# Re-laid slot-index tables and a gate path moved off the Vector engine, in the routing step before the expert FFN

A Trainium2 kernel in raw Bass, reviewed for correctness before it was run.

## The reference

~~~python
import numpy as np
import jax
import jax.numpy as jnp
def _softmax(x, axis=-1):
    return jax.nn.softmax(x, axis=axis)
def _gelu(x):
    return jax.nn.gelu(x, approximate=True)
def _silu(x):
    return jax.nn.silu(x)
def _sigmoid(x):
    return jax.nn.sigmoid(x)
def _layernorm(x, axis=-1, eps=1e-05):
    m = jnp.mean(x, axis=axis, keepdims=True)
    v = jnp.var(x, axis=axis, keepdims=True)
    return (x - m) / jnp.sqrt(v + eps)
def _scatter_add(tgt, idx, src, axis=0):
    return tgt.at[idx].add(src)
def _segment_sum(src, seg, n):
    return jax.ops.segment_sum(src, seg, n)
kernel_name = 'mk_xattn_ffn_d1_seqx_r4_236a9b'
def setup_inputs(seed: int=0):
    np.random.seed(seed)
    _w = jnp.asarray
    def _rec_inputs():
        import jax
        import jax.numpy as jnp
        _rk = jax.random.key(seed)
        x = -0.0002928 + 1 * jax.random.normal(jax.random.fold_in(_rk, 1), (2, 1024, 256), jnp.float32)
        _lenS = 1024 - jax.random.randint(jax.random.fold_in(_rk, 7), (2,), 0, max(1, 1024 // 4) + 1, jnp.int32)
        _lenS2 = 154 - jax.random.randint(jax.random.fold_in(_rk, 8), (2,), 0, max(1, 154 // 4) + 1, jnp.int32)
        _ctx_1024P = jax.random.normal(jax.random.fold_in(_rk, 11), (2, 16, 256), jnp.float32)
        _ctx_1024c = jax.random.dirichlet(jax.random.fold_in(_rk, 511), 0.3 * jnp.ones((16,), jnp.float32), (2, 154))
        _ctx_1024t = jnp.einsum('bsk,bkd->bsd', _ctx_1024c, _ctx_1024P)
        _ctx_1024t = _ctx_1024t * jax.lax.rsqrt(jnp.mean(jnp.square(_ctx_1024t)) + 1e-12) * 0.953939
        ctx_1024 = 0.000227908 + 0.99994 * (_ctx_1024t + 0.3 * jax.random.normal(jax.random.fold_in(_rk, 611), (2, 154, 256), jnp.float32))
        return (x, ctx_1024)
    x, ctx_1024 = _rec_inputs()
    def _L0_xattn_setup():
        import jax, jax.numpy as jnp
        import numpy as np
        HEADS = 16
        key = jax.random.key(seed)
        ks = jax.random.split(key, 6)
        b, n, m, dim = (2, 512, 128, 256)
        s = dim ** (-0.5)
        return {'x': jax.random.normal(ks[0], (b, n, dim), jnp.float32), 'mem': jax.random.normal(ks[1], (b, m, dim), jnp.float32), 'Wq': jax.random.normal(ks[2], (dim, dim), jnp.float32) * s, 'Wkv': jax.random.normal(ks[3], (dim, 2 * dim), jnp.float32) * s, 'Wout': jax.random.normal(ks[4], (dim, dim), jnp.float32) * s, 'bout': jnp.zeros((dim,), jnp.float32)}
    _L0_xattn_all = _L0_xattn_setup()
    _L0_xattn_in = {k: v for k, v in _L0_xattn_all.items() if k in ('Wq', 'Wkv', 'Wout', 'bout')}
    del _L0_xattn_all
    def _L0_ffn_setup():
        import jax, jax.numpy as jnp
        import numpy as np
        key = jax.random.key(seed)
        k0, k1, k2, k3 = jax.random.split(key, 4)
        B, S, D, F, E = (8, 512, 256, 512, 8)
        x = jax.random.normal(k0, (B, S, D), dtype=jnp.float32)
        Wg = jax.random.normal(k1, (D, E), dtype=jnp.float32) * 0.02
        W1 = jax.random.normal(k2, (E, D, F), dtype=jnp.float32) * 0.02
        W2 = jax.random.normal(k3, (E, F, D), dtype=jnp.float32) * 0.02
        return {'x': x, 'Wg': Wg, 'W1': W1, 'W2': W2}
    _L0_ffn_all = _L0_ffn_setup()
    _L0_ffn_in = {k: v for k, v in _L0_ffn_all.items() if k in ('Wg', 'W1', 'W2')}
    del _L0_ffn_all
    return {'x': x, 'ctx_1024': ctx_1024, 'L0_xattn_Wq': _L0_xattn_in['Wq'], 'L0_xattn_Wkv': _L0_xattn_in['Wkv'], 'L0_xattn_Wout': _L0_xattn_in['Wout'], 'L0_xattn_bout': _L0_xattn_in['bout'], 'L0_ffn_Wg': _L0_ffn_in['Wg'], 'L0_ffn_W1': _L0_ffn_in['W1'], 'L0_ffn_W2': _L0_ffn_in['W2']}
def reference(x, ctx_1024, L0_xattn_Wq, L0_xattn_Wkv, L0_xattn_Wout, L0_xattn_bout, L0_ffn_Wg, L0_ffn_W1, L0_ffn_W2):
    import jax
    import jax.numpy as jnp
    def _L0_xattn_ref(x, mem, Wq, Wkv, Wout, bout):
        import jax, jax.numpy as jnp
        import numpy as np
        HEADS = 16
        b, n, dim = x.shape
        h = HEADS
        d = dim // h
        scale = d ** (-0.5)
        mem_len = mem.shape[1]
        q = x @ Wq
        xc = jnp.concatenate((mem, x), axis=1)
        kv = xc @ Wkv
        k, v = jnp.split(kv, 2, axis=-1)
        def to_heads(t):
            bb, nn, _ = t.shape
            return t.reshape(bb, nn, h, d).transpose(0, 2, 1, 3)
        q, k, v = (to_heads(q), to_heads(k), to_heads(v))
        dots = jnp.einsum('bhid,bhjd->bhij', q, k) * scale
        j = dots.shape[-1]
        i_idx = jnp.arange(n)[:, None]
        j_idx = jnp.arange(j)[None, :]
        mask = j_idx > i_idx + mem_len
        dots = jnp.where(mask[None, None], -jnp.inf, dots)
        attn = jax.nn.softmax(dots, axis=-1)
        out = jnp.einsum('bhij,bhjd->bhid', attn, v)
        out = out.transpose(0, 2, 1, 3).reshape(b, n, dim)
        return out @ Wout + bout
    def _L0_ffn_ref(x, Wg, W1, W2):
        import jax, jax.numpy as jnp
        import numpy as np
        B, S, D = x.shape
        E = Wg.shape[1]
        T = B * S
        cap = max(1, T // E)
        xt = x.reshape(T, D)
        logits = xt @ Wg
        probs = jax.nn.softmax(logits, axis=-1)
        pT = probs.T
        _, top_idx = jax.lax.top_k(pT, cap)
        sel = jnp.zeros((E, T), dtype=bool).at[jnp.arange(E)[:, None], top_idx].set(True)
        masked = jnp.where(sel, pT, -jnp.inf)
        assigned = sel.any(axis=0)
        tok2exp = jnp.where(assigned, jnp.argmax(masked, axis=0), jnp.argmax(pT, axis=0))
        weights = jnp.take_along_axis(probs, tok2exp[:, None], axis=1)[:, 0]
        out = jnp.zeros_like(xt)
        for e in range(E):
            gate = jnp.where(tok2exp == e, weights, 0.0)
            h = jax.nn.gelu(xt @ W1[e], approximate=False) @ W2[e]
            out = out + gate[:, None] * h
        return out.reshape(B, S, D)
    x = x + _L0_xattn_ref(_layernorm(x, axis=-1), ctx_1024, L0_xattn_Wq, L0_xattn_Wkv, L0_xattn_Wout, L0_xattn_bout)
    x = x + _L0_ffn_ref(_layernorm(x, axis=-1), L0_ffn_Wg, L0_ffn_W1, L0_ffn_W2)
    return x
_drawn_inputs = setup_inputs
def setup_inputs(seed=0):
    import zlib
    import numpy as np
    out = dict(_drawn_inputs(seed))
    spreads = {'L0_xattn_bout': (0.0, 0.1)}
    factors = {'L0_ffn_Wg': 4.095, 'L0_ffn_W1': 3.907, 'L0_ffn_W2': 3.83}
    for name, (base, spread) in spreads.items():
        noise = np.random.default_rng([zlib.crc32(name.encode()), seed]).standard_normal(out[name].shape)
        drawn = base * np.exp(spread * noise) if base else spread * noise
        out[name] = jnp.asarray(drawn.astype(out[name].dtype))
    for name, factor in factors.items():
        out[name] = (out[name] * factor).astype(out[name].dtype)
    return out
~~~

## The kernel before

This version passed the check below.

Parts that the change does not touch are left out, as marked.

~~~python
from contextlib import ExitStack
import concourse.bass as bass
from concourse import mybir
F32 = mybir.dt.float32
BF16 = mybir.dt.bfloat16
I32 = mybir.dt.int32
U32 = mybir.dt.uint32
U16 = mybir.dt.uint16
ALU = mybir.AluOpType
ACT = mybir.ActivationFunctionType
AX = mybir.AxisListType
P = 128
NB = 2
S = 1024
M = 154
D = 256
KT = D // P
H = 16
HD = D // H
NG = 4
GH = H // NG
J = M + S
JT = -(-J // P)
JP = JT * P
QT = S // P
T = NB * S
TT = T // P
E = 8
F = 512
FT = F // P
CAP = T // E
NS = (T + E * (P - 1)) // P + 1
SCALE = float(HD) ** -0.5
EPS = 1e-5
NPROD = 6
QPART = [0, 0, 1, 1, 0, 2]
KPART = [0, 1, 0, 1, 2, 0]
NPIECES = 10
NREM = 3
NSQ = 6
SCALE_CUTS = 4
XW = 2 * D
RING = 4
XRING = 6
NST = 3
NS = -(-NS // RING) * RING
NS_MOST = (T // P + E // 2) // RING * RING
RUN = 4
KROWS = NPROD * HD
SROWS = KROWS + 2
VC = 32
SAFE = 70.0
NEG = -1.0e30
def first_query(t):
    return max(0, t * P - M)
STEP_TILES = [[0], [5, 6], [4, 7], [3, 8, 9], [1], [2]]
assert sorted(sum(STEP_TILES, [])) == list(range(JT))
STEPS = []
# ... lines 59 to 65 left out
NSTEP = len(STEPS)
# ... lines 67 to 74 left out
NPIECE = sum(len(max_pieces(qt)) for qt in range(QT))
# ... lines 76 to 86 left out
VALUE_PIECES = [halves(sorted(((t, a, z, c0 - q0) for (t, q0, c0) in step for (a, z) in split_at_bank(q0, S)),
                              key=lambda p: -p[1])) for step in STEPS]
LAST = NB * NG - 1
SHORT = JT - 1
SHORT_KEYS = J - SHORT * P
assert SHORT_KEYS <= 32 and GH == 4 and any(len(tiles) > 1 and tiles[-1] == SHORT for tiles in STEP_TILES)
NARROW = STEP_TILES.index([1])
def xattn_ffn(nc, x, ctx, Wq, Wkv, Wout, bout, Wg, W1, W2, out, rows_d, qd, kd, sums_d, recs_d, force_shift=False):
    es = ExitStack()
    with es:
        def sb(name, shape, dt=F32):
            return es.enter_context(nc.sbuf_tensor(name, shape, dt))
        def sem(name):
            return es.enter_context(nc.semaphore(name))
# ... lines 101 to 106 left out
        VN = NB * JT * D
        v_all = wts[:, E * KT * F + E * FT * D - VN:].rearrange("p (b t n) -> p b t n", b=NB, t=JT)
        E_EARLY = (E * FT * D - VN) // (FT * D)
# ... lines 110 to 189 left out
        ps = es.enter_context(nc.psum_tensor("ps", [P, 4096], F32))
# ... lines 191 to 284 left out
        tot_there = sem("tot_there")
        tot_done = sem("tot_done")
        n_ready = sem("n_ready")
        route_made = sem("route_made")
        size_done = sem("size_done")
        rank_ready = sem("rank_ready")
        of_tile_done = sem("of_tile_done")
        tile_v_done = sem("tile_v_done")
        row_v_done = sem("row_v_done")
        gate_v_done = sem("gate_v_done")
        gates_ready = sem("gates_ready")
        texp_done = sem("texp_done")
        tile_made = sem("tile_made")
        slots_ready = sem("slots_ready")
        idx_done = sem("idx_done")
        index_there = sem("index_there")
        fx_ready = sem("fx_ready")
        fx_done = sem("fx_done")
        fh_ready = sem("fh_ready")
# ... lines 304 to 308 left out
        def jobs_of(b):
# ... lines 310 to 313 left out
            return q, k, v, flip
        q0, k0, v0, flip0 = jobs_of(0)
        q1, k1, v1, flip1 = jobs_of(1)
        JOBS = ([("c", 0), ("c", 1), k0[0][0], k0[1][0]] + flip0[0] + [k1[0][0], k1[1][0],
                q0[0][0], v0[0], k0[0][1], ("s", 0), ("w", 0)] + flip0[1]
                + [v0[1], q0[0][1], k0[0][2], q0[1][0], k0[1][1], v0[2], q0[1][1], ("g", 0), k0[1][2], v0[3]] + flip1[0]
                + [v0[4], ("l", 0), q1[0][0]] + flip1[1]
                + [k1[0][1], ("m", 0), q1[1][0], ("n", 0), q1[0][1], k1[1][1], k1[0][2], v1[0], ("o", 0), q1[1][1], ("l", 1),
                   k1[1][2], v1[1], ("m", 1), v1[2], v1[3], v1[4], ("n", 1), ("o", 1)])
        NBK = 8
# ... lines 324 to 328 left out
        QK = [n for n, j in enumerate(JOBS) if j[0] in "qk"]
        TR = [n for n, j in enumerate(JOBS) if j[0] in "tc"]
        def pieces_until(b, m):
            return 1 + max(i for i, jn in enumerate(QK) if JOBS[jn][1] == b and JOBS[jn][2] <= m)
        VJ = [n for n, j in enumerate(JOBS) if j[0] == "v"]
        PER_HALF = 5
        PER_B = PER_HALF * KT
# ... lines 336 to 338 left out
        assert sorted(n2_col(i) for i in range(len(QK))) == list(range(len(QK)))
        def stores(slot, n):
            return len([i for i in range(n) if i % NPIECES == slot])
        work_at = [0]
        def work(n):
            a = mid[:, work_at[0]:work_at[0] + n]
            work_at[0] += n
            assert work_at[0] <= NB * NG * S
            return a
        of_tile = work(TT * NS // 2).bitcast(BF16).rearrange("p (n t) -> p n t", t=TT)
        token_v = work(2 * TT * NS // 2).bitcast(BF16).rearrange("p (c n t) -> p c n t", c=2, t=TT)
        gate_v = work(TT * 3 * NS // 2).bitcast(BF16).rearrange("p (t c n) -> p t c n", t=TT, c=3)
        in_tile = [work(RUN * P // 2).bitcast(BF16).rearrange("p (c i) -> p c i", i=RUN) for _ in range(TT // RUN)]
        xT_sb = [work(D) for _ in range(2)]
        hT_sb = [work(F) for _ in range(2)]
        y_sb = [work(D) for _ in range(RING)]
        xs_sb = [work(XW) for _ in range(XRING)]
        WTILES = list(range(QT)) + [12, 13, 14, 15, 8, 9, 10, 11]
        WBANK = [0, 1, 2, 3, 1, 7, 2, 3] + [1, 7, 2, 3] * 2
        BACK = [0, 6]
        HC = GH * HD
# ... lines 360 to 362 left out
        TE = TT * E
# ... lines 364 to 372 left out
        r_one = rwork(0, P)
        r_int = rwork(0, P).bitcast(I32)
        r_low = rwork(0, P)
        r_key = [rwork(0, P) for _ in range(2)]
# ... lines 377 to 393 left out
        r_nt = rwork(1, E)
        r_end = rwork(1, E)
        r_pos = rwork(1, TT)
        r_up = rwork(1, TT)
        r_lo = rwork(1, TT // 2).bitcast(BF16)
        r_gint = rwork(1, TT).bitcast(I32)
        r_gate = rwork(1, TT)
        r_gs = rwork(1, TT * 3 // 2).bitcast(BF16).rearrange("p (c t) -> p c t", t=TT)
        r_mark = rwork(1, NS)
        r_tilev = rwork(1, TT // 2).bitcast(BF16)
        fcol_n = flat[:, QT * D:QT * D + RUN * P // 2].bitcast(BF16).rearrange("p (c i) -> p c i", i=RUN)
        none_v = flat[:, QT * D + RUN * P // 2:QT * D + RUN * P // 2 + NS].bitcast(BF16)
        r_tx = rwork(2, NS * E)
        lower_e = rwork(2, P // 2).bitcast(BF16)
        ident_2 = rwork(2, P // 2).bitcast(BF16)
        slot_tok = sb("slot_tok", [P, NS], U32)
        slot_gate = sb("slot_gate", [P, NS])
        more = sb("more", [P, 1], I32)
        r_texp = sb("r_texp", [P, NS], I32)
        LOW = 14
        WEIGHTS = [[float(1 << sh) for sh in range(14, -1, -2)], [float(1 << sh) / (2 << LOW) for sh in range(LOW - 2, -1, -2)]]
        UPPER = len(WEIGHTS[0])
        ROUNDS = UPPER + len(WEIGHTS[1])
        r_cmp = [flat[:, FT * D * 6 + i * P:FT * D * 6 + (i + 1) * P] for i in range(2 * UPPER)]
        TO_TILES = float(3 << 29)
        APART = 4096.0
# ... lines 420 to 437 left out
        def _(sp):
# ... lines 439 to 456 left out
            for i in range(2):
                sp.dma_start(k_st[i][KROWS:SROWS, :, :].rearrange("p h n -> p (h n)").rearrange("p (a n) -> p a n", n=P),
                             ones_b[0:SROWS - KROWS, None, :].broadcast_to([SROWS - KROWS, GH * JP // P, P])).then_inc(ones_rows, 16)
                sp.dma_start(q_st[i][KROWS:SROWS, :, :].rearrange("p h n -> p (h n)").rearrange("p (a n) -> p a n", n=P),
                             zeros_b[0:SROWS - KROWS, None, :].broadcast_to([SROWS - KROWS, GH * S // P, P])).then_inc(ones_rows, 16)
            def store_pieces(i0, i1):
                for i in range(i0, i1):
# ... lines 464 to 557 left out
        def _(pool):
# ... lines 559 to 597 left out
            for i in range(len(QK)):
# ... lines 599 to 602 left out
                nc.gpsimd.tensor_tensor(piece[:, i % NPIECES, 2, 0:w], rem[:, i % NREM, 0:w],
                                        piece[:, i % NPIECES, 1, 0:w], ALU.subtract).then_inc(low_done, 1)
            pool.wait_ge(low_done, len(QK))
            pool.wait_ge(vcopy_done, len(VJ) // 2)
            for pa in range(2):
                load_v(pa, 0, 0)
            pool.wait_ge(vcopy_done, len(VJ))
            def scale(g):
                b, k, at = g // NG, g % NG // 2, GH * HD * (g % 2)
                pool.wait_ge(v_in, min(g + 4, 2 * NG))
# ... lines 613 to 621 left out
            for g in range(2 * NG - 1):
# ... lines 623 to 625 left out
                if g > 0:
                    scale(g - 1)
            scale(2 * NG - 2)
            pool.wait_ge(pv_done, 2 * NG * NSTEP + 2)
            nc.gpsimd.memset(r_one, 1.0).then_inc(route_made, 1)
            nc.gpsimd.memset(r_keep, 1.0).then_inc(route_made, 1)
            nc.gpsimd.memset(r_ind[:, 0:TT], 0.0).then_inc(route_made, 1)
            nc.gpsimd.tensor_tensor(lower_e, before[:, :], prev_e[:, :], ALU.subtract).then_inc(route_made, 1)
            nc.gpsimd.memset(none_v[:, 0:NS], float(T // P)).then_inc(route_made, 1)
            nc.gpsimd.memset(none_v[:, NS:], 0.0).then_inc(route_made, 1)
            nc.gpsimd.tensor_scalar(ident_2, ident_b[:, :], 2.0, None, ALU.mult).then_inc(route_made, 1)
            nc.gpsimd.tensor_scalar(fcol_n, fcol[:, :, None].broadcast_to([P, P, RUN]), -1.0, None, ALU.mult).then_inc(route_made, 1)
            nc.gpsimd.tensor_scalar(r_mark, fcol[:, 0:NS], float(P), TO_TILES, ALU.mult, ALU.add).then_inc(route_made, 1)
            nc.gpsimd.tensor_scalar(r_tilev, fcol[:, 0:TT], float(P), float(T), ALU.mult, ALU.subtract).then_inc(route_made, 1)
            pool.wait_ge(route_made, 10)
            nc.gpsimd.memset(r_keep.rearrange("p (t e) -> p t e", e=E)[:, :, 0:1], 0.0).then_inc(route_made, 1)
            nc.gpsimd.tensor_scalar(lower_e, lower_e, 1.0 / TT, None, ALU.mult).then_inc(route_made, 1)
            for half in range(2):
                pool.wait_ge(cand_made, 1 + UPPER * half)
                for n, w in enumerate(WEIGHTS[half]):
                    if n + 1 < UPPER:
                        for j in range(1, 3):
                            nc.gpsimd.tensor_scalar(r_cmp[2 * n + j - 1], r_key[half], 1.0 / w, (3 - j) / 4.0, ALU.mult,
                                                    ALU.add).then_inc(cmp_made, 1)
            pool.wait_ge(idx_done, 1)
            pool.wait_ge(rows_sent, 16 * 2 * (TT // 4))
            def take(k):
                pool.sem_inc(index_there, 1)
                pool.indirect_dma_start(xs_sb[k % XRING], None, rows_d[:, :], bass.IndirectOffsetOnAxis(slot_tok[:, k:k + 1], 0),
                                        bounds_check=T - 1, oob_is_err=False).then_inc(xs_in[k % XRING], 16)
            out_rows = out.rearrange("b s d -> (b s) d")
            def give(k):
                pool.wait_ge(fy_done, k + 1 + 2)
                pool.sem_inc(index_there, 1)
                pool.indirect_dma_start(out_rows, bass.IndirectOffsetOnAxis(slot_tok[:, k:k + 1], 0), y_sb[k % RING], None,
                                        bounds_check=T - 1, oob_is_err=False).then_inc(sent[k % RING], 16)
            for k in range(XRING):
                take(k)
# ... lines 664 to 676 left out
        def _(act):
# ... lines 678 to 693 left out
            for jn, job in enumerate(JOBS):
# ... lines 695 to 698 left out
                if job[0] == "t":
                    q4, k = job[2], job[3]
                    nc.scalar.copy(xcT[:, b, k, M + 512 * q4:M + 512 * q4 + 512], bk).then_inc(tr_done, 1)
                    nt += 1
                    if nt == KT:
                        root(1)
                elif job[0] == "w":
                    nc.scalar.copy(woT, bk.rearrange("p (k n) -> p k n", k=KT)).then_inc(woT_done, 1)
                elif job[0] == "l":
                    nc.scalar.copy(lxT, bk[:, 0:S // 4]).then_inc(lxT_done, 1)
                elif job[0] == "c":
                    nc.scalar.copy(xcT[:, b, :, 0:M], bk[:, 0:KT * M].rearrange("p (k n) -> p k n", k=KT)).then_inc(tr_done, 1)
                elif job[0] == "v":
                    nc.scalar.copy(v_all[:, b, job[2]:job[2] + 2, :], bk.rearrange("p (t n) -> p t n", t=2)).then_inc(vcopy_done, 1)
                else:
                    w, sl = job[4], nqk % NPIECES
                    if nqk >= NPIECES:
                        act.wait_ge(qk_out[sl], 16 * (nqk // NPIECES))
                    nc.scalar.copy(piece[:, sl, 0, 0:w], bk[:, 0:w]).then_inc(hi_done, 1)
                if part_due is not None:
                    square(part_due)
# ... lines 720 to 729 left out
            def exps(g0):
                for s in range(NSTEP):
                    c0 = STEPS[s][0][2]
                    c1 = STEPS[s][-1][2] + S - STEPS[s][-1][1]
                    for r in range(GH):
# ... lines 735 to 738 left out
                        nc.scalar.activation(pbuf[:, s % 2, r, c0:end], st_ps[(s * GH + r) % NST][:, c0:end], ACT.Exp,
                                             scale=SCALE).then_inc(exp_done, 1)
            for g in range(2 * NG):
                exps(g)
            def take_raw(n, half):
# ... lines 744 to 747 left out
                else:
                    act.wait_ge(pv_done, 2 * NG * NSTEP + 2)
                nc.scalar.copy(raw[:, 512 * half:512 * half + 512], o_ps[:, 512 * half:512 * half + 512]).then_inc(last_raw, 1)
            def take_back(n, half):
                act.wait_ge(back_ready, n + 1)
                nc.scalar.copy(pk[GH * HD:P, 1, 1, 512 * half:512 * half + 512],
                               bank(BACK[half])[GH * HD:P, :]).then_inc(back_done, 1)
            def normal(t):
                nc.scalar.activation((xn2a if t < QT else xn2b)[:, t % QT, :], xres[:, t, :], ACT.Identity,
                                     bias=shift2[:, t:t + 1], scale=rstd[:, t:t + 1]).then_inc(xn2s_done, 1)
            take_raw(0, 1)
            take_raw(1, 0)
# ... lines 760 to 773 left out
            def compare(i):
                half, n = i // UPPER, i % UPPER
                act.wait_ge(cand_made, i + 1)
                nc.scalar.activation(r_side, r_key[half], ACT.Sign, scale=-1.0 / (WEIGHTS[half][n - 1] if n else 1.0),
                                     bias=cand[:, :] if n else start_c[:, half:half + 1],
                                     accum_out=cnt_a[:, 0:1]).then_inc(acnt_done, 1)
            with nc.allow_low_precision(reason="counts of at most 128"):
                for i in range(ROUNDS):
                    compare(i)
                    if i < ROUNDS - 1:
                        normal(TT - ROUNDS + 1 + i)
                act.wait_ge(cand_made, ROUNDS + 1)
                act.wait_ge(cmp_made, 2 * (ROUNDS - 1))
                nc.scalar.activation(r_side, r_cmp[2 * (ROUNDS - UPPER) - 1], ACT.Sign, scale=-1.0, bias=cand[:, :],
                                     accum_out=lt_n[:, 0:1]).then_inc(acnt_done, 1)
            nc.scalar.activation(warm[:, 4:5], ones_b[0:1, 0:1], ACT.Gelu)
            act.wait_ge(of_tile_done, 1)
            nc.scalar.activation(token_v[:, 1, :, :], of_tile, ACT.Identity, scale=frow[:, 0:1]).then_inc(row_v_done, 1)
            act.wait_ge(texp_done, 2)
            act.wait_ge(w1_in, 16 * E)
            def ffn_w(k):
                e = act.value_load(r_texp[0:1, k:k + 1], min_val=0, max_val=E - 1)
                act.wait_ge(fh_ready, k + 1)
                nc.scalar.copy(w1c_sb[k % 2], w1_sb[:, bass.ds(e * (KT * F), KT * F)]).then_inc(fw_done, 1)
            def ffn_x(k):
                act.wait_ge(fx_ready, k + 1)
                act.wait_ge(fh_ready, k + 1)
                nc.scalar.copy(xT_sb[k % 2], bank(k % 2)[:, 0:D]).then_inc(fx_done, 1)
            def ffn_h(k):
                act.wait_ge(fh_ready, k + 1 + 2)
                act.wait_ge(fy_ready, k + 1)
                nc.scalar.activation(hT_sb[k % 2], bank(2 + k % 2), ACT.Gelu).then_inc(fg_done, 1)
            def tiles(k0, k1):
                ffn_w(k0)
                ffn_x(k0)
                ffn_w(k0 + 1)
                ffn_x(k0 + 1)
                for k in range(k0, k1):
                    ffn_h(k)
                    if k0 < k < k1 - 1:
                        ffn_x(k + 1)
                    if k + 2 < k1:
# ... lines 816 to 821 left out
        def _(pe):
# ... lines 823 to 1091 left out
            for n in range(8, TT):
# ... lines 1093 to 1095 left out
                wout(n)
            def keep_running(n):
                for _ in range(n):
                    nc.tensor.matmul(bank(4)[:, 0:P], ones_b[:, :], same_e[:, :], start=True, stop=True)
# ... lines 1100 to 1102 left out
            for i in range(ROUNDS):
# ... lines 1104 to 1108 left out
                nc.tensor.matmul(at[:, 0:2], same_e[:, :], cnt_d[:, 0:2], start=False, stop=True,
                                 skip_group_check=True).then_inc(tot_ready, 1)
                keep_running(9)
            at = bank(5)[:, 0:1]
            nc.tensor.matmul(at, ones_b[:, :], offset_b[:, 3:4], start=True, stop=False, skip_group_check=True)
            pe.wait_ge(acnt_done, ROUNDS + 1)
            nc.tensor.matmul(at, same_h[:, :], lt_n[:, 0:1], start=False, stop=False, skip_group_check=True)
            pe.wait_ge(cnt_done, ROUNDS + 1)
            nc.tensor.matmul(at, same_h[:, :], eq_n[:, 0:1], start=False, stop=False, skip_group_check=True)
            nc.tensor.matmul(at, prev_e[:, :], eq_n[:, 0:1], start=False, stop=True, skip_group_check=True).then_inc(tot_ready, 1)
            pe.wait_ge(sel_done, 1)
            nc.tensor.matmul(bank(6)[:, 0:P], r_sel, ident_2, start=True, stop=True).then_inc(selT_ready, 1)
            pe.wait_ge(ind_done, 1)
            nc.tensor.matmul(bank(2)[:, 0:P], r_ind[:, TT:], ones_b[:, :], start=True, stop=True).then_inc(tot_there, 1)
            rank = bank(1)[:, 0:TE]
            nc.tensor.matmul(rank, before[:, :], r_ind[:, TT:], start=True, stop=False, skip_group_check=True)
            nc.tensor.matmul(rank, unbefore, r_ind[:, 0:TE], start=False, stop=False, skip_group_check=True)
            pe.wait_ge(tot_done, 1)
            nc.tensor.matmul(bank(0)[:, 0:1], same_s[:, :], r_tot[:, 0:1], start=True, stop=True)
            nc.tensor.matmul(bank(0)[:, E:2 * E], r_tot, same_s[:, 0:TE:TT], start=True, stop=True).then_inc(n_ready, 1)
            nc.tensor.matmul(rank, r_tot, prev_s, start=False, stop=False, skip_group_check=True)
            pe.wait_ge(size_done, 1)
            nc.tensor.matmul(rank, r_size, lower_e, start=False, stop=True, skip_group_check=True).then_inc(rank_ready, 1)
            keep_running(20)
            pe.wait_ge(tile_v_done, 1)
            nc.tensor.matmul(bank(3)[:, 0:2 * NS], ones_b[:, :], none_v, start=True, stop=False, skip_group_check=True)
            pe.wait_ge(row_v_done, 1)
            for t in range(TT):
                pe.wait_ge(tile_made, t // RUN + 1)
                last = nc.tensor.matmul(bank(3)[:, 0:2 * NS], in_tile[t // RUN][:, :, t % RUN],
                                        token_v[:, :, :, t].rearrange("p c n -> p (c n)"), start=False, stop=(t == TT - 1),
                                        skip_group_check=True)
            last.then_inc(slots_ready, 1)
            keep_running(40)
            pe.wait_ge(gate_v_done, 1)
            for t in range(TT):
                last = nc.tensor.matmul(bank(5)[:, 0:3 * NS], in_tile[t // RUN][:, :, t % RUN],
                                        gate_v[:, t, :, :].rearrange("p c n -> p (c n)"), start=(t == 0), stop=(t == TT - 1))
            last.then_inc(gates_ready, 1)
            def ffn_xt(k):
                pe.wait_ge(xs_in[k % XRING], 16 * (k // XRING + 1))
                pe.wait_ge(fx_done, k + 1)
                for kk in range(KT):
                    last = nc.tensor.transpose(bank(k % 2)[:, kk * P:(kk + 1) * P], xs_sb[k % XRING][:, kk * P:(kk + 1) * P],
                                               ident[:, :])
                last.then_inc(fx_ready, 1)
            def ffn_w1(k, chunks=range(FT)):
                pe.wait_ge(fw_done, k + 1)
# ... lines 1157 to 1164 left out
                    last.then_inc(fh_ready, 1)
            def ffn_w2(k):
                pe.wait_ge(fv_done, k + 1)
                pe.wait_ge(fg_done, k + 1 + 2)
                pe.wait_ge(fy_done, k + 1)
                for kk in range(FT):
                    last = nc.tensor.matmul(bank(6 + k % 2)[:, 0:D], hT_sb[k % 2][:, kk * P:(kk + 1) * P],
                                            w2c_sb[k % 2][:, kk * D:(kk + 1) * D], start=(kk == 0), stop=(kk == FT - 1))
                last.then_inc(fy_ready, 1)
            keep_running(20)
            pe.wait_ge(texp_done, 2)
            def tiles(k0, k1):
                ffn_xt(k0)
                ffn_w1(k0, range(FT - 2))
                ffn_xt(k0 + 1)
                ffn_w1(k0, range(FT - 2, FT))
                for k in range(k0, k1):
                    if k + 1 < k1:
                        ffn_w1(k + 1)
                    if k + 2 < k1:
                        ffn_xt(k + 2)
                    ffn_w2(k)
            tiles(0, NS_MOST)
# ... lines 1188 to 1191 left out
        def _(v):
# ... lines 1193 to 1200 left out
            nc.vector.memset(xcT[:, :, :, J:JP], 0.0).then_inc(pad_done, 1)
            def count(ins):
                steps[0] += 1
                ins.then_inc(dve_step, 1)
# ... lines 1205 to 1218 left out
            def scale_rows(tiles, src, dst, done):
                for t in tiles:
                    nc.vector.tensor_scalar(dst(t), src(t), mv[:, t, 0:1], rstd[:, t:t + 1],
                                            ALU.subtract, ALU.mult).then_inc(done, 1)
            def normalise(c, rooted, src, dst, done):
                refine(c, rooted)
# ... lines 1225 to 1250 left out
            def cut_piece(i):
# ... lines 1252 to 1255 left out
                nc.vector.tensor_tensor(rem[:, i % NREM, 0:w], job_bank(QK[i])[:, 0:w],
                                        piece[:, i % NPIECES, 0, 0:w], ALU.subtract).then_inc(lo_done, 1)
                v.wait_ge(sq_done, i + 1)
                nc.vector.reduce_max(n2[:, n2_col(i):n2_col(i) + 1], sq[:, i % NSQ, 0:w], AX.X).then_inc(norm_done, 1)
            EARLY = 4
# ... lines 1261 to 1277 left out
            def head_constants():
# ... lines 1279 to 1281 left out
                indices(ALU.logical_shift_right, 4)
                nc.vector.tensor_scalar(heads[:, :], fcol[:, :], frow[:, 0:1], None, ALU.is_equal).then_inc(heads_made, 1)
                v.wait_ge(heads_made, 1)
            def expert_constants():
# ... lines 1286 to 1335 left out
            def first_logits(b):
# ... lines 1337 to 1340 left out
                seq(nc.vector.tensor_tensor(mine.rearrange("p (c i) e -> p c i e", i=2),
                                            job_bank(jn)[:, 0:2 * P].rearrange("p (i c e) -> p c i e", i=2, c=4)[:, :, :, 0:E],
                                            std1[:, b * QT:(b + 1) * QT].rearrange("p (c i) -> p c i", i=2)[:, :, :, None]
                                            .broadcast_to([P, 4, 2, E]), ALU.mult))
                nc.vector.tensor_tensor(mine, mine, bw[:, None, :].broadcast_to([P, QT, E]), ALU.add).then_inc(lx_done, 1)
            def add_bias(n):
                if n == 0:
                    v.wait_ge(bias_in, 16)
                nc.vector.tensor_tensor(xres[:, 2 * n:2 * n + 2, :], xres[:, 2 * n:2 * n + 2, :],
                                        bias[:, None, :].broadcast_to([P, 2, D]), ALU.add).then_inc(biased, 1)
            def between(i):
                if i == 3:
# ... lines 1353 to 1392 left out
            def take_maxima(pa, g0):
# ... lines 1394 to 1407 left out
                nc.vector.tensor_tensor(shift[:, :, :, 1].rearrange("p q h -> p h q"), mrow[:, :, :], hi,
                                        ALU.subtract).then_inc(sh_done[pa], 1)
                v.wait_ge(shT_ready[pa], g0 // 2 + 1)
                nc.vector.tensor_copy(shiftT[:, :], st_ps[0][0:2 * GH, 0:512].bitcast(BF16)).then_inc(shT_ask[pa], 1)
# ... lines 1412 to 1483 left out
            def below_top(t0, t1):
                v.wait_ge(dve_step, top_step[t0])
                nc.vector.tensor_tensor(pr[:, t0:t1, :], lx[:, t0:t1, :], r_max[:, t0:t1, None].broadcast_to([P, t1 - t0, E]),
                                        ALU.subtract).then_inc(dve_step, 1)
                steps[0] += 1
            def divide(n, half):
# ... lines 1490 to 1492 left out
                nc.vector.tensor_tensor(on_sb[:, half, HC:].rearrange("p (g d) -> p g d", d=HD), src[:, :, 0:HD],
                                        rec[:, half, :, None].broadcast_to([P, 4 * GH, HD]), ALU.mult).then_inc(on_done, 1)
            x1_row(0)
            x1_row(1)
# ... lines 1497 to 1533 left out
            seq(nc.vector.scalar_tensor_tensor(rstd[:, :], nt1[:, :], 1.5, rstd[:, :], ALU.add, ALU.mult))
            nc.vector.tensor_tensor(pr, pr, rstd[:, :, None].broadcast_to([P, TT, E]), ALU.mult).then_inc(lsub_done, 1)
            nc.vector.scalar_tensor_tensor(shift2[:, :], mv[:, :, 0], -1.0, rstd[:, :], ALU.mult, ALU.mult).then_inc(refined, 1)
            v.wait_ge(lexp_done, 1)
# ... lines 1538 to 1547 left out
            for half, weights in enumerate(WEIGHTS):
                if half == 1:
                    nc.vector.scalar_tensor_tensor(r_key[1], r_key[0], cand[:, :], r_low, ALU.subtract, ALU.add).then_inc(cand_made, 1)
                    v.wait_ge(cand_made, i + 1)
                for n, w in enumerate(weights):
# ... lines 1553 to 1561 left out
                    if i == 0:
                        seq(nc.vector.tensor_scalar(r_int, bits, (1 << LOW) - 1, None, ALU.bitwise_and))
                        seq(nc.vector.tensor_scalar(r_low, r_int, 0.5 / (1 << LOW), 0.25 + 0.25 / (1 << LOW), ALU.mult, ALU.add))
                    if n:
                        count(nc.vector.tensor_scalar(nxt[:, :], cand[:, :], 4.0, -2.25, ALU.mult, ALU.add))
                    v.wait_ge(tot_ready, i + 1)
                    if n:
                        v.wait_ge(dve_step, steps[0])
                    moved = nc.vector.tensor_scalar(ndig[:, :], bank(1 + i % 2)[:, 0:3], float(CAP) - 0.5, nxt[:, :] if n else 0.75,
                                                    ALU.is_ge, ALU.add, accum_out=cand[:, :])
                    if n + 1 < len(weights) or half == 1:
# ... lines 1573 to 1576 left out
                    i += 1
            v.wait_ge(route_made, 12)
            v.wait_ge(cmp_made, 2 * (ROUNDS - 1))
            nc.vector.tensor_scalar(r_eq, r_cmp[2 * (ROUNDS - UPPER) - 1], cand[:, :], 0.0, ALU.is_equal, ALU.add,
                                    accum_out=eq_n[:, 0:1]).then_inc(cnt_done, 1)
            v.wait_ge(cnt_done, ROUNDS + 1)
            seq(nc.vector.tensor_tensor_scan(r_scan, r_one, r_eq, 0.0, ALU.mult, ALU.add))
            v.wait_ge(acnt_done, ROUNDS + 1)
            seq(nc.vector.scalar_tensor_tensor(r_order, r_side, APART, r_scan, ALU.mult, ALU.add))
            v.wait_ge(tot_ready, ROUNDS + 1)
            nc.vector.tensor_scalar(r_sel, r_order, bank(5)[:, 0:1], float(CAP), ALU.add, ALU.is_le).then_inc(sel_done, 1)
            v.wait_ge(selT_ready, 1)
            held3 = r_held.rearrange("p (t e) -> p t e", e=E)
            peak3 = r_peak.rearrange("p (t e) -> p t e", e=E)
            t3 = r_tmp.rearrange("p (e t) -> p t e", e=E)
            seq(nc.vector.tensor_tensor(held3.bitcast(I32), bank(6)[:, 0:P].rearrange("p (e t) -> p t e", e=E).bitcast(I32), pr.bitcast(I32),
                                        ALU.bitwise_or))
            seq(nc.vector.tensor_tensor_scan(r_peak, r_keep, r_held, 0.0, ALU.mult, ALU.max))
            nc.vector.tensor_tensor(r_ind3[:, 1:, :], peak3.rearrange("p t e -> p e t"),
                                    peak3[:, :, E - 1:E].rearrange("p t e -> p e t").broadcast_to([P, E, TT]), ALU.is_equal).then_inc(ind_done, 1)
            v.wait_ge(ind_done, 1)
            count(nc.vector.tensor_tensor(r_hot, r_ind[:, TT:], r_ind[:, 0:TE], ALU.subtract))
            v.wait_ge(tot_there, 1)
            nc.vector.tensor_copy(r_tot, bank(2)[:, 0:P]).then_inc(tot_done, 1)
            v.wait_ge(tot_done, 1)
            count(nc.vector.tensor_scalar(r_gint, peak3[:, :, E - 1].bitcast(I32), (1 << 30) - 1, None, ALU.bitwise_and))
            v.wait_ge(n_ready, 1)
            seq(nc.vector.tensor_scalar(r_base, bank(0)[:, 0:1], P / 2 - 0.5, TO_TILES, ALU.add, ALU.add))
            nc.vector.tensor_scalar(r_size, zeros_b[:, :], r_base, TO_TILES, ALU.add, ALU.subtract).then_inc(size_done, 1)
            v.wait_ge(size_done, 1)
            count(nc.vector.tensor_scalar(r_nt, bank(0)[:, E:2 * E], P / 2 - 0.5, TO_TILES, ALU.add, ALU.add))
            v.wait_ge(rank_ready, 1)
            seq(nc.vector.tensor_tensor(r_tmp, bank(1)[:, 0:TE], r_hot, ALU.mult))
            seq(nc.vector.reduce_sum(r_pos, t3, AX.X))
            seq(nc.vector.tensor_scalar(r_up, r_pos, -(P / 2 - 0.5), TO_TILES, ALU.add, ALU.add))
            nc.vector.tensor_tensor(of_tile, r_up[:, None, :].broadcast_to([P, NS, TT]), r_mark[:, :, None].broadcast_to([P, NS, TT]),
                                    ALU.is_equal).then_inc(of_tile_done, 1)
            seq(nc.vector.scalar_tensor_tensor(r_lo, r_up, TO_TILES, r_pos, ALU.subtract, ALU.subtract))
            v.wait_ge(of_tile_done, 1)
            nc.vector.tensor_tensor(token_v[:, 0, :, :], of_tile, r_tilev[:, None, :].broadcast_to([P, NS, TT]), ALU.mult).then_inc(tile_v_done, 1)
            for i in range(TT // RUN):
                nc.vector.tensor_tensor(in_tile[i], fcol_n, r_lo[:, None, RUN * i:RUN * (i + 1)].broadcast_to([P, P, RUN]),
                                        ALU.is_equal).then_inc(tile_made, 1)
            seq(nc.vector.tensor_scalar(r_nt, r_nt, TO_TILES, 1.0 / P, ALU.subtract, ALU.mult))
            count(nc.vector.tensor_tensor_scan(r_end, r_one[:, 0:E], r_nt, 0.0, ALU.mult, ALU.add))
            v.wait_ge(slots_ready, 1)
            with nc.allow_low_precision(reason="sums of two whole numbers, at most 2 * T"):
                nc.vector.tensor_reduce(slot_tok[:, :], bank(3)[:, 0:2 * NS].rearrange("p (c n) -> p n c", c=2), AX.X,
                                        ALU.add).then_inc(idx_done, 1)
            v.wait_ge(dve_step, steps[0])
            tx = r_tx.rearrange("p (j e) -> p j e", e=E)
            seq(nc.vector.tensor_tensor(tx, r_end[:, None, :].broadcast_to([P, NS, E]),
                                        fcol[:, 0:NS, None].broadcast_to([P, NS, E]), ALU.is_le))
            seq(nc.vector.reduce_sum(r_exp, tx, AX.X))
            nc.vector.tensor_scalar(r_texp[:, :], r_exp, float(E - 1), None, ALU.min).then_inc(texp_done, 1)
            nc.vector.tensor_scalar(more[:, :], r_end[:, E - 1:E], float(NS_MOST), None, ALU.is_gt).then_inc(texp_done, 1)
            gate = r_gint.bitcast(F32)
            seq(nc.vector.tensor_copy(r_gs[:, 0, :], gate))
            seq(nc.vector.tensor_tensor(r_gate, gate, r_gs[:, 0, :], ALU.subtract))
            seq(nc.vector.tensor_copy(r_gs[:, 1, :], r_gate))
            seq(nc.vector.tensor_tensor(r_gs[:, 2, :], r_gate, r_gs[:, 1, :], ALU.subtract))
            nc.vector.tensor_tensor(gate_v, of_tile.rearrange("p n t -> p t n")[:, :, None, :].broadcast_to([P, TT, 3, NS]),
                                    r_gs.rearrange("p c t -> p t c")[:, :, :, None].broadcast_to([P, TT, 3, NS]), ALU.mult).then_inc(gate_v_done, 1)
            v.wait_ge(gates_ready, 1)
            seq(nc.vector.tensor_scalar(slot_gate[:, :], bank(5)[:, 0:NS], 2.0, None, ALU.mult))
            for part in range(1, 3):
                seq(nc.vector.scalar_tensor_tensor(slot_gate[:, :], bank(5)[:, part * NS:(part + 1) * NS], 2.0, slot_gate[:, :],
                                                   ALU.mult, ALU.add))
            def ffn_y(k):
                v.wait_ge(fy_ready, k + 1 + 2)
                v.wait_ge(xs_in[k % XRING], 16 * (k // XRING + 1))
                if k >= RING:
# ... lines 1649 to 1651 left out
            def ffn_v(k):
                e = v.value_load(r_texp[0:1, k:k + 1], min_val=0, max_val=E - 1)
                v.wait_ge(fy_ready, k + 1)
                nc.vector.tensor_copy(w2c_sb[k % 2], w2_sb[:, bass.ds(e * (FT * D), FT * D)]).then_inc(fv_done, 1)
            def tiles(k0, k1):
                for k in range(k0, k0 + 2):
                    ffn_v(k)
                for k in range(k0, k1):
                    ffn_y(k)
                    if k + 2 < k1:
# ... lines 1662 to 1670 left out
_INS = ["x", "ctx_1024", "L0_xattn_Wq", "L0_xattn_Wkv", "L0_xattn_Wout", "L0_xattn_bout",
        "L0_ffn_Wg", "L0_ffn_W1", "L0_ffn_W2"]
_OUTS = [((NB, S, D), "float32")]
_SCRATCH = [("token_rows", (T, XW), F32),
# ... lines 1675 to 1678 left out
def kernel(**inputs):
# ... lines 1680 to 1684 left out
    for name in _INS:
        a = _np.ascontiguousarray(inputs[name])
        arrays[f"in_{name}"] = a
        args.append(nc.dram_tensor(f"in_{name}", a.shape, mybir.dt.from_np(a.dtype), kind="ExternalInput").ap())
    for i, (shape, dtype) in enumerate(_OUTS):
        args.append(nc.dram_tensor(f"out_{i}", shape, mybir.dt.from_np(_np.dtype(dtype)), kind="ExternalOutput").ap())
    for name, shape, dtype in _SCRATCH:
        args.append(nc.dram_tensor(name, shape, dtype, kind="Internal").ap())
# ... lines 1693 to 1696 left out
~~~

## The change

The change shortens the routing section between attention and the expert FFN. `of_tile` and `token_v` become token-tile-major, so each tile's matmul operand is contiguous, and `r_tilev` is materialised at full width. GpSimd now splits the gate into three bf16 parts, and ScalarE copies the parts into PSUM for the one Vector multiply that builds `gate_v`. The gate matmuls move behind the first FFN transpose, so the tensor engine starts the FFN while the gates are still being prepared.

~~~diff
--- before.py
+++ after.py
@@ -290,8 +290,12 @@
         rank_ready = sem("rank_ready")
         of_tile_done = sem("of_tile_done")
         tile_v_done = sem("tile_v_done")
         row_v_done = sem("row_v_done")
+        selT_read = sem("selT_read")
+        gint_made = sem("gint_made")
+        gate_cut = sem("gate_cut")
+        gate_there = sem("gate_there")
         gate_v_done = sem("gate_v_done")
         gates_ready = sem("gates_ready")
         texp_done = sem("texp_done")
         tile_made = sem("tile_made")
@@ -344,10 +348,10 @@
             a = mid[:, work_at[0]:work_at[0] + n]
             work_at[0] += n
             assert work_at[0] <= NB * NG * S
             return a
-        of_tile = work(TT * NS // 2).bitcast(BF16).rearrange("p (n t) -> p n t", t=TT)
-        token_v = work(2 * TT * NS // 2).bitcast(BF16).rearrange("p (c n t) -> p c n t", c=2, t=TT)
+        of_tile = work(TT * NS // 2).bitcast(BF16).rearrange("p (t n) -> p t n", t=TT)
+        token_v = work(2 * TT * NS // 2).bitcast(BF16).rearrange("p (t c n) -> p t c n", t=TT, c=2)
         gate_v = work(TT * 3 * NS // 2).bitcast(BF16).rearrange("p (t c n) -> p t c n", t=TT, c=3)
         in_tile = [work(RUN * P // 2).bitcast(BF16).rearrange("p (c i) -> p c i", i=RUN) for _ in range(TT // RUN)]
         xT_sb = [work(D) for _ in range(2)]
         hT_sb = [work(F) for _ in range(2)]
@@ -399,9 +403,10 @@
         r_gint = rwork(1, TT).bitcast(I32)
         r_gate = rwork(1, TT)
         r_gs = rwork(1, TT * 3 // 2).bitcast(BF16).rearrange("p (c t) -> p c t", t=TT)
         r_mark = rwork(1, NS)
-        r_tilev = rwork(1, TT // 2).bitcast(BF16)
+        r_tilev = rwork(1, TT * NS // 2).bitcast(BF16).rearrange("p (t n) -> p t n", t=TT)
+        gate_ps = bank(6)[:, 0:3 * TT].rearrange("p (c t) -> p c t", c=3)
         fcol_n = flat[:, QT * D:QT * D + RUN * P // 2].bitcast(BF16).rearrange("p (c i) -> p c i", i=RUN)
         none_v = flat[:, QT * D + RUN * P // 2:QT * D + RUN * P // 2 + NS].bitcast(BF16)
         r_tx = rwork(2, NS * E)
         lower_e = rwork(2, P // 2).bitcast(BF16)
@@ -635,9 +640,10 @@
             nc.gpsimd.memset(none_v[:, NS:], 0.0).then_inc(route_made, 1)
             nc.gpsimd.tensor_scalar(ident_2, ident_b[:, :], 2.0, None, ALU.mult).then_inc(route_made, 1)
             nc.gpsimd.tensor_scalar(fcol_n, fcol[:, :, None].broadcast_to([P, P, RUN]), -1.0, None, ALU.mult).then_inc(route_made, 1)
             nc.gpsimd.tensor_scalar(r_mark, fcol[:, 0:NS], float(P), TO_TILES, ALU.mult, ALU.add).then_inc(route_made, 1)
-            nc.gpsimd.tensor_scalar(r_tilev, fcol[:, 0:TT], float(P), float(T), ALU.mult, ALU.subtract).then_inc(route_made, 1)
+            nc.gpsimd.tensor_scalar(r_tilev, fcol[:, 0:TT, None].broadcast_to([P, TT, NS]), float(P), float(T),
+                                    ALU.mult, ALU.subtract).then_inc(route_made, 1)
             pool.wait_ge(route_made, 10)
             nc.gpsimd.memset(r_keep.rearrange("p (t e) -> p t e", e=E)[:, :, 0:1], 0.0).then_inc(route_made, 1)
             nc.gpsimd.tensor_scalar(lower_e, lower_e, 1.0 / TT, None, ALU.mult).then_inc(route_made, 1)
             for half in range(2):
@@ -646,8 +652,17 @@
                     if n + 1 < UPPER:
                         for j in range(1, 3):
                             nc.gpsimd.tensor_scalar(r_cmp[2 * n + j - 1], r_key[half], 1.0 / w, (3 - j) / 4.0, ALU.mult,
                                                     ALU.add).then_inc(cmp_made, 1)
+            pool.wait_ge(gint_made, 1)
+            gate = r_gint.bitcast(F32)
+            nc.gpsimd.tensor_copy(r_gs[:, 0, :], gate).then_inc(gate_cut, 1)
+            pool.wait_ge(gate_cut, 1)
+            nc.gpsimd.tensor_tensor(r_gate, gate, r_gs[:, 0, :], ALU.subtract).then_inc(gate_cut, 1)
+            pool.wait_ge(gate_cut, 2)
+            nc.gpsimd.tensor_copy(r_gs[:, 1, :], r_gate).then_inc(gate_cut, 1)
+            pool.wait_ge(gate_cut, 3)
+            nc.gpsimd.tensor_tensor(r_gs[:, 2, :], r_gate, r_gs[:, 1, :], ALU.subtract).then_inc(gate_cut, 1)
             pool.wait_ge(idx_done, 1)
             pool.wait_ge(rows_sent, 16 * 2 * (TT // 4))
             def take(k):
                 pool.sem_inc(index_there, 1)
@@ -787,9 +802,12 @@
                 nc.scalar.activation(r_side, r_cmp[2 * (ROUNDS - UPPER) - 1], ACT.Sign, scale=-1.0, bias=cand[:, :],
                                      accum_out=lt_n[:, 0:1]).then_inc(acnt_done, 1)
             nc.scalar.activation(warm[:, 4:5], ones_b[0:1, 0:1], ACT.Gelu)
             act.wait_ge(of_tile_done, 1)
-            nc.scalar.activation(token_v[:, 1, :, :], of_tile, ACT.Identity, scale=frow[:, 0:1]).then_inc(row_v_done, 1)
+            nc.scalar.activation(token_v[:, :, 1, :], of_tile, ACT.Identity, scale=frow[:, 0:1]).then_inc(row_v_done, 1)
+            act.wait_ge(gate_cut, 4)
+            act.wait_ge(selT_read, 1)
+            nc.scalar.copy(gate_ps, r_gs).then_inc(gate_there, 1)
             act.wait_ge(texp_done, 2)
             act.wait_ge(w1_in, 16 * E)
             def ffn_w(k):
                 e = act.value_load(r_texp[0:1, k:k + 1], min_val=0, max_val=E - 1)
@@ -1135,17 +1153,18 @@
             pe.wait_ge(row_v_done, 1)
             for t in range(TT):
                 pe.wait_ge(tile_made, t // RUN + 1)
                 last = nc.tensor.matmul(bank(3)[:, 0:2 * NS], in_tile[t // RUN][:, :, t % RUN],
-                                        token_v[:, :, :, t].rearrange("p c n -> p (c n)"), start=False, stop=(t == TT - 1),
+                                        token_v[:, t, :, :].rearrange("p c n -> p (c n)"), start=False, stop=(t == TT - 1),
                                         skip_group_check=True)
             last.then_inc(slots_ready, 1)
-            keep_running(40)
-            pe.wait_ge(gate_v_done, 1)
-            for t in range(TT):
-                last = nc.tensor.matmul(bank(5)[:, 0:3 * NS], in_tile[t // RUN][:, :, t % RUN],
-                                        gate_v[:, t, :, :].rearrange("p c n -> p (c n)"), start=(t == 0), stop=(t == TT - 1))
-            last.then_inc(gates_ready, 1)
+            keep_running(56)
+            def gates():
+                pe.wait_ge(gate_v_done, 1)
+                for t in range(TT):
+                    last = nc.tensor.matmul(bank(5)[:, 0:3 * NS], in_tile[t // RUN][:, :, t % RUN],
+                                            gate_v[:, t, :, :].rearrange("p c n -> p (c n)"), start=(t == 0), stop=(t == TT - 1))
+                last.then_inc(gates_ready, 1)
             def ffn_xt(k):
                 pe.wait_ge(xs_in[k % XRING], 16 * (k // XRING + 1))
                 pe.wait_ge(fx_done, k + 1)
                 for kk in range(KT):
@@ -1170,12 +1189,13 @@
                 for kk in range(FT):
                     last = nc.tensor.matmul(bank(6 + k % 2)[:, 0:D], hT_sb[k % 2][:, kk * P:(kk + 1) * P],
                                             w2c_sb[k % 2][:, kk * D:(kk + 1) * D], start=(kk == 0), stop=(kk == FT - 1))
                 last.then_inc(fy_ready, 1)
-            keep_running(20)
             pe.wait_ge(texp_done, 2)
             def tiles(k0, k1):
                 ffn_xt(k0)
+                if k0 == 0:
+                    gates()
                 ffn_w1(k0, range(FT - 2))
                 ffn_xt(k0 + 1)
                 ffn_w1(k0, range(FT - 2, FT))
                 for k in range(k0, k1):
@@ -1588,19 +1608,20 @@
             v.wait_ge(selT_ready, 1)
             held3 = r_held.rearrange("p (t e) -> p t e", e=E)
             peak3 = r_peak.rearrange("p (t e) -> p t e", e=E)
             t3 = r_tmp.rearrange("p (e t) -> p t e", e=E)
-            seq(nc.vector.tensor_tensor(held3.bitcast(I32), bank(6)[:, 0:P].rearrange("p (e t) -> p t e", e=E).bitcast(I32), pr.bitcast(I32),
-                                        ALU.bitwise_or))
+            nc.vector.tensor_tensor(held3.bitcast(I32), bank(6)[:, 0:P].rearrange("p (e t) -> p t e", e=E).bitcast(I32), pr.bitcast(I32),
+                                    ALU.bitwise_or).then_inc(selT_read, 1)
+            v.wait_ge(selT_read, 1)
             seq(nc.vector.tensor_tensor_scan(r_peak, r_keep, r_held, 0.0, ALU.mult, ALU.max))
             nc.vector.tensor_tensor(r_ind3[:, 1:, :], peak3.rearrange("p t e -> p e t"),
                                     peak3[:, :, E - 1:E].rearrange("p t e -> p e t").broadcast_to([P, E, TT]), ALU.is_equal).then_inc(ind_done, 1)
             v.wait_ge(ind_done, 1)
             count(nc.vector.tensor_tensor(r_hot, r_ind[:, TT:], r_ind[:, 0:TE], ALU.subtract))
             v.wait_ge(tot_there, 1)
             nc.vector.tensor_copy(r_tot, bank(2)[:, 0:P]).then_inc(tot_done, 1)
             v.wait_ge(tot_done, 1)
-            count(nc.vector.tensor_scalar(r_gint, peak3[:, :, E - 1].bitcast(I32), (1 << 30) - 1, None, ALU.bitwise_and))
+            nc.vector.tensor_scalar(r_gint, peak3[:, :, E - 1].bitcast(I32), (1 << 30) - 1, None, ALU.bitwise_and).then_inc(gint_made, 1)
             v.wait_ge(n_ready, 1)
             seq(nc.vector.tensor_scalar(r_base, bank(0)[:, 0:1], P / 2 - 0.5, TO_TILES, ALU.add, ALU.add))
             nc.vector.tensor_scalar(r_size, zeros_b[:, :], r_base, TO_TILES, ALU.add, ALU.subtract).then_inc(size_done, 1)
             v.wait_ge(size_done, 1)
@@ -1608,13 +1629,13 @@
             v.wait_ge(rank_ready, 1)
             seq(nc.vector.tensor_tensor(r_tmp, bank(1)[:, 0:TE], r_hot, ALU.mult))
             seq(nc.vector.reduce_sum(r_pos, t3, AX.X))
             seq(nc.vector.tensor_scalar(r_up, r_pos, -(P / 2 - 0.5), TO_TILES, ALU.add, ALU.add))
-            nc.vector.tensor_tensor(of_tile, r_up[:, None, :].broadcast_to([P, NS, TT]), r_mark[:, :, None].broadcast_to([P, NS, TT]),
+            nc.vector.tensor_tensor(of_tile, r_up[:, :, None].broadcast_to([P, TT, NS]), r_mark[:, None, :].broadcast_to([P, TT, NS]),
                                     ALU.is_equal).then_inc(of_tile_done, 1)
             seq(nc.vector.scalar_tensor_tensor(r_lo, r_up, TO_TILES, r_pos, ALU.subtract, ALU.subtract))
             v.wait_ge(of_tile_done, 1)
-            nc.vector.tensor_tensor(token_v[:, 0, :, :], of_tile, r_tilev[:, None, :].broadcast_to([P, NS, TT]), ALU.mult).then_inc(tile_v_done, 1)
+            nc.vector.tensor_tensor(token_v[:, :, 0, :], of_tile, r_tilev, ALU.mult).then_inc(tile_v_done, 1)
             for i in range(TT // RUN):
                 nc.vector.tensor_tensor(in_tile[i], fcol_n, r_lo[:, None, RUN * i:RUN * (i + 1)].broadcast_to([P, P, RUN]),
                                         ALU.is_equal).then_inc(tile_made, 1)
             seq(nc.vector.tensor_scalar(r_nt, r_nt, TO_TILES, 1.0 / P, ALU.subtract, ALU.mult))
@@ -1629,15 +1650,11 @@
                                         fcol[:, 0:NS, None].broadcast_to([P, NS, E]), ALU.is_le))
             seq(nc.vector.reduce_sum(r_exp, tx, AX.X))
             nc.vector.tensor_scalar(r_texp[:, :], r_exp, float(E - 1), None, ALU.min).then_inc(texp_done, 1)
             nc.vector.tensor_scalar(more[:, :], r_end[:, E - 1:E], float(NS_MOST), None, ALU.is_gt).then_inc(texp_done, 1)
-            gate = r_gint.bitcast(F32)
-            seq(nc.vector.tensor_copy(r_gs[:, 0, :], gate))
-            seq(nc.vector.tensor_tensor(r_gate, gate, r_gs[:, 0, :], ALU.subtract))
-            seq(nc.vector.tensor_copy(r_gs[:, 1, :], r_gate))
-            seq(nc.vector.tensor_tensor(r_gs[:, 2, :], r_gate, r_gs[:, 1, :], ALU.subtract))
-            nc.vector.tensor_tensor(gate_v, of_tile.rearrange("p n t -> p t n")[:, :, None, :].broadcast_to([P, TT, 3, NS]),
-                                    r_gs.rearrange("p c t -> p t c")[:, :, :, None].broadcast_to([P, TT, 3, NS]), ALU.mult).then_inc(gate_v_done, 1)
+            v.wait_ge(gate_there, 1)
+            nc.vector.tensor_tensor(gate_v, of_tile[:, :, None, :].broadcast_to([P, TT, 3, NS]),
+                                    gate_ps.rearrange("p c t -> p t c")[:, :, :, None].broadcast_to([P, TT, 3, NS]), ALU.mult).then_inc(gate_v_done, 1)
             v.wait_ge(gates_ready, 1)
             seq(nc.vector.tensor_scalar(slot_gate[:, :], bank(5)[:, 0:NS], 2.0, None, ALU.mult))
             for part in range(1, 3):
                 seq(nc.vector.scalar_tensor_tensor(slot_gate[:, :], bank(5)[:, part * NS:(part + 1) * NS], 2.0, slot_gate[:, :],
~~~

## The check

The check is the build for the chip, then a run in the instruction-level simulator with its race detector on. The run must end, and the outputs must be finite and agree with the reference within bounds. The ways it can end:

A. it passes
B. a data race: two accesses to the same memory (SBUF, PSUM or DRAM) that nothing orders, a PSUM bank conflict among them
C. a semaphore race: a wait that different increments can meet, or an increment or clear that is not ordered with a wait and can change what the wait sees
D. deadlock or hang: instructions wait on each other for ever, whether the build finds the cycle, the simulator stops, or the run times out
E. NaN or inf turns up in an output or on the way
F. wrong values: finite, but they differ from the reference by more than the check allows
G. a read of memory that was never written or still holds another tile's data, or an access out of bounds
H. the build refuses the kernel: no space, an operand or instruction that the hardware rules do not allow, or a check of the builder such as low-precision accumulation
I. the chip stops the program with an error

## The review, before the run

Sizes used below: TT = 16, E = 8, NS = 24, NS_MOST = 20.

**PSUM bank 6 (`gate_ps`).** This is a new use of a bank that already has others.
- PE writes selT there. DVE reads it in the `bitwise_or`, which now does `.then_inc(selT_read, 1)`. ACT waits `act.wait_ge(selT_read, 1)` before `nc.scalar.copy(gate_ps, r_gs)`.
- DVE reads `gate_ps` only after `v.wait_ge(gate_there, 1)`.
- PE next writes bank 6 in `ffn_w2(0)`. That comes after `gates()`, which waits on `gate_v_done`, the increment carried by the instruction that reads `gate_ps`.
- In between, PE touches other banks, among them bank 4 (`keep_running`), bank 0 (`ffn_xt(0)`) and bank 5 (`gates`). No two engines meet in bank 6 unordered.
- The copy fills all 48 fp32 columns. The PSUM page of the Trainium skill requires a 4-byte write dtype from ScalarE and at most one PSUM tensor input on a Vector instruction. Both hold.

**Gate split on GpSimd.** `r_gint` is released by `gint_made`, and pool waits for it. Each dependent step waits for the one before through `gate_cut` 1, 2 and 3. This is needed because back-to-back Pool instructions are not a barrier. ACT waits for `gate_cut` 4, and pool is the only incrementer, with 4 increments in total. The mixed fp32/bf16 subtract has a precedent in the `low_done` code. The numerics are still a three-part bf16 split.

**Lost `dve_step` counts.**
- The held3 operation now waits on `selT_read`, so the scan still sees `r_held`.
- `r_gint` no longer has a DVE reader.
- `r_hot` stays counted and is covered by the wait in `seq(r_base)`.
- `steps[0]` is tallied in Python, so the totals stay consistent.
- `value_load(r_texp…)` on DVE is ordered through `gates_ready`, because PE waits `texp_done` 2 before `gates()`.

**Order on PE and deadlock.**
- PE waits `texp_done` 2, then runs `ffn_xt(0)`, then `gates()`.
- `ffn_xt(0)` needs `xs_in[0]` from `take(0)`. That needs `idx_done`, `rows_sent` and the finished gate split, none of which depends on `gates_ready`.
- It also needs `fx_done` ≥ 1. The two-step offset is set in code not shown and should not depend on DVE passing `gates_ready`, since ACT produces this semaphore.
- `gates()` needs `gate_v_done`, then `gate_there`, then `gate_cut` and `of_tile_done`. All are earlier work.
- `if k0 == 0` is static, so the gates are emitted once.

**Banks 0 and 5.** DVE's last read of bank 0 (`r_nt`) precedes `texp_done`. Bank 5 was last read for `r_sel`, long before `gate_v_done`. `slot_gate` reads bank 5 after `gates_ready`.

**Layouts.**
- `of_tile` compares `r_up[:, :, None]` with `r_mark[:, None, :]`, both [P, 16, 24].
- `token_v[:, t, :, :]` flattens to 48 columns in c-then-n order, matching `none_v` and the `(c n)` reduction.
- `r_tilev` holds 128t − 2048, exact in bf16.
- `gate_v` is [P, 16, 3, 24] on both inputs. `work` sizes are unchanged.

**`token_v` writers.** DVE writes `[:, :, 0, :]` and ACT writes `[:, :, 1, :]` with no order between them. They are now interleaved 48-byte runs, but the bytes are disjoint. Only a detector using bounding ranges would object. PE waits `tile_v_done` and `row_v_done` before reading either.

**`r_tilev` ordering.** Pool writes it among the first ten `route_made` increments. DVE waits for 12 before using it.

**Least trusted place.** `rwork(1, TT * NS // 2)` grows from 8 to 192 columns, and the size and aliasing of region 1 are not shown. An overrun would be a build assertion or a race with a neighbouring buffer. Every pool write to the region waits for the final `pv_done`, and `r_tilev` is consumed before `texp_done`, so the exposure is narrow. `bank` must also be defined before `gate_ps`, which is likely because `ps` is created far above.

Chances: A 80%, B 7%, C 2%, D 3%, E 1%, F 2%, G 1%, H 4%, I 0%.

Forecast: A

## The result

The version passed the check. It also gave the right result on a Trainium2 chip.

## Which parts matter

Each of these was run through the same check:

- the change without its part at lines 1612 to 1639 (from `nc.vector.tensor_tensor(of_tile, r_up[:, None, :].broadcast_to([P, NS,`) of the kernel before: was refused by the build ("ValueError: Cannot broadcast to fewer dimensions /   line 1714, in kernel: xattn_ffn(nc, *args) /   line 1211, in xattn_ffn: @blk.vector")

## Why

Three parts of the change carry the risk, and each holds up.

**Layout.** `r_tilev`, `of_tile` and `token_v` are redefined as `p t n`, `p t n` and `p t c n`, and their readers and writers change with them.
- PE's slice `token_v[:, t, :, :]` still gives 2 × 24 = 48 columns, c before n. The reduction over `"p (c n) -> p n c"` expects that order.
- The run with lines 1612 to 1639 left as before was refused with "Cannot broadcast to fewer dimensions", inside the Vector block.
- The old `r_tilev[:, None, :].broadcast_to([P, NS, TT])` fits that message: on the new three-dimensional `r_tilev` it has four dimensions, cut to three. The message does not name the line.

**Bank 6.** selT is read by the `bitwise_or` that carries `selT_read`. ScalarE writes `gate_ps` after `act.wait_ge(selT_read, 1)` and `act.wait_ge(gate_cut, 4)`.
- The wait on `gate_cut` already implies the one on `selT_read`. DVE issues the `r_gint` instruction after `v.wait_ge(selT_read, 1)`, its `gint_made` releases GpSimd, and GpSimd raises `gate_cut`.
- DVE reads the bank after `v.wait_ge(gate_there, 1)`.
- PE next writes bank 6 in `ffn_w2(0)`. In code order that follows `gates()`, whose `pe.wait_ge(gate_v_done, 1)` waits for DVE's read.
- Had the DVE read lacked `gate_there`, nothing would order ScalarE's write before it (not run).

**Place of `gates()`.** PE runs `ffn_xt(0)`, then `gates()`, then the W1 matmuls.
- `ffn_xt(0)` needs the first gather, which needs `idx_done`, `rows_sent` and the split steps ahead of it in GpSimd's program (GpSimd itself waits for `gate_cut` 3), not `gates_ready`.
- Placed after the first `ffn_w2`, it would hang (not run). In code order PE would stop at `pe.wait_ge(fv_done, k + 1)`, ahead of `gates()`. In the printed lines DVE raises `fv_done` only in `ffn_v`, after `v.wait_ge(gates_ready, 1)`, which `gates()` would have to raise.
- `pe.wait_ge(texp_done, 2)` now stands before both `ffn_xt(0)` and `gates()`. DVE's reads of banks 0 and 1, for `r_nt` and `r_tmp`, come before `texp_done` in DVE's order. The same wait carries `r_texp` through `gates_ready` to DVE's own `value_load`.

**Numbers.** GpSimd forms the three bf16 parts with the same four operations as DVE did. Copying them to fp32 PSUM is exact. Multiplying by the 0/1 `of_tile` gives the part itself or zero, both exact in bf16. `r_tilev` holds multiples of 128 from −2048 to −128, exact in bf16.

**Space.** `r_tilev` grows from 8 to 192 words in region 1. Building and running clean shows that the space held and that the detector found no unordered overlap.

**Not settled.**
- No run removes a single wait, so which of the new waits are necessary is not shown by a run.
- The starting increments of `fx_done` and `fy_done` sit in omitted lines. That the run ended shows they arrive in time.
- No timing is printed, so any gain in speed is unproven.

## On a chip

The version also gave the right result on a Trainium2 chip, by the result above, so the simulator pass is backed there. What stays open is timing: the PSUM page of the Trainium skill says that the hardware does not make colliding accesses to one bank and quadrant wait: it raises an error, and data can come out wrong. A good result samples only some interleavings. The orders traced through bank 6 rest on semaphores and program order in the code, not on luck.

## The review in hindsight

The forecast was right. The deciding step was following bank 6 from selT through `gate_ps` to `ffn_w2(0)` and finding a semaphore at each handover. Checking that `ffn_xt(0)` needs nothing behind `gates_ready` closed the deadlock question, apart from `fx_done`.

One argument went further than its source. The review said of the waits between the GpSimd steps, "This is needed because back-to-back Pool instructions are not a barrier." The GPSIMD page of the Trainium skill describes stale reads of partitions that a different core wrote. Each step of the split reads the same partitions that the previous step wrote, so the page's case is not this one. The page does not say that such a read is safe without a wait, so the waits should stay. Whether the detector would demand these waits was not run.

The review named `selT_read` as the wait that keeps ScalarE's write behind DVE's read of the bank, which is right; it did not note that `gate_cut` 4 already implies it through `gint_made`.

On `fx_done` it relied on "should not depend on DVE passing `gates_ready`". The starting increments are in omitted code, so it could not close that from the lines shown. The run did.

## What to carry to other kernels

When a table's layout changes, change its definition and every reader and writer together: the run with lines 1612 to 1639 of the Vector block left old was refused by the build, but a mismatch whose shapes still fit may not be. When a PSUM bank gains a use between two others, write down for each handover the semaphore that carries it, and include program order on the next writer. When work moves later on one engine, list every wait placed before it and check that none is fed, directly or through another engine, by an engine waiting for that work.
